# A change to a kernel

A Trainium2 kernel in Tile. Each change is traced through the code before it is run; then its result is given, and at the end why.

## The inputs

From the reference program:

~~~python
kernel_name = 'mk_macaron_d2_jaxref_r8_6e0142'
~~~

The reference program's inputs, by name, type and shape:

~~~text
L0_attn_x: float32 [8, 256, 128]
L0_attn_ln_gamma: float32 [128]
L0_attn_ln_beta: float32 [128]
L0_attn_w_qkv: float32 [128, 3072]
L0_attn_w_out: float32 [1024, 128]
L0_attn_b_out: float32 [128]
L0_ffn_ew: float32 [6, 3]
L0_ffn_act_w: float32 [6]
L0_ffn_We: float32 [20, 128, 128]
L0_ffn_be: float32 [20, 128]
L0_ffn_Wq: float32 [6, 128, 128]
L0_ffn_Wk: float32 [6, 128, 128]
L0_ffn_Wv: float32 [6, 128, 128]
L0_ffn_Wo: float32 [6, 128, 128]
L0_ffn_ln_g: float32 [128]
L0_ffn_ln_b: float32 [128]
L1_attn_in_proj_w: float32 [512, 128]
L1_attn_conv1d_w: float32 [256, 1, 4]
L1_attn_conv1d_bias: float32 [256]
L1_attn_x_proj_w: float32 [96, 256]
L1_attn_dt_proj_w: float32 [256, 64]
L1_attn_dt_proj_b: float32 [256]
L1_attn_A_log: float32 [256, 16]
L1_attn_D: float32 [256]
L1_attn_conv1db_w: float32 [256, 1, 4]
L1_attn_conv1db_bias: float32 [256]
L1_attn_x_projb_w: float32 [96, 256]
L1_attn_dt_projb_w: float32 [256, 64]
L1_attn_dt_projb_b: float32 [256]
L1_attn_A_b_log: float32 [256, 16]
L1_attn_D_b: float32 [256]
L1_attn_out_proj_w: float32 [128, 256]
L1_attn_fft_conv_w: float32 [512, 512, 5]
L1_attn_fft_conv_b: float32 [512]
L1_ffn_gate_w: float32 [128, 8]
L1_ffn_w1: float32 [8, 128, 64]
L1_ffn_w2: float32 [8, 64, 128]
L1_ffn_w3: float32 [8, 128, 64]
~~~

## The kernel

This version passes the check below. Parts that the changes do not touch are left out, as marked.

~~~python
from contextlib import ExitStack
import numpy as np
import concourse.bass as bass
import concourse.tile as tile
from concourse import mybir
from concourse._compat import with_exitstack
from concourse.masks import make_identity
F32 = mybir.dt.float32
BF16 = mybir.dt.bfloat16
AF = mybir.ActivationFunctionType
ALU = mybir.AluOpType
AX = mybir.AxisListType
PSUM = bass.MemoryType.PSUM
P = 128
B, S, D = 8, 256, 128
CT = 512
NCH = B * S // CT
NT = CT // P
NODES = 6
FH, FD = 8, 16
CELL = []
_first = 0
# ... lines 23 to 32 left out
AH, AD = 16, 64
NG = AH // 4
E, EH = 8, 64
DI, DS, DR, K = 256, 16, 64, 4
COLS = {}
# ... lines 38 to 56 left out
NCOLS = _at
def psum(ctx, tc):
    return ctx.enter_context(tc.tile_pool(name="ps", bufs=2, space=PSUM, reuse_waits="tile"))
def ln_stats(nc, pool, nhalf, src, eps):
    n = src.shape[1]
    st = pool.tile([P, n, 6], F32, tag="ln_st", name="ln_st", bufs=2)
    mv = pool.tile([P, n, 2], F32, tag="ln_mv", name="ln_mv", bufs=2)
    for i in range(n):
        nc.vector.bn_stats(st[:, i, :], src[:, i, :])
        nc.vector.bn_aggr(mv[:, i, :], st[:, i, :])
    ve = pool.tile([P, n], F32, tag="ln_ve", name="ln_ve", bufs=2)
    nc.gpsimd.tensor_scalar(ve, mv[:, :, 1], float(eps), None, ALU.add)
    rs = pool.tile([P, n], F32, tag="ln_rs", name="ln_rs", bufs=2)
    nc.gpsimd.tensor_tensor(rs, ve, nhalf[:, 0:n], ALU.pow)
    return mv, rs
def ln_apply(nc, src, dst, mv, rs):
    for i in range(src.shape[1]):
        nc.vector.tensor_scalar(
            dst[:, i, :], src[:, i, :], mv[:, i, 0:1], rs[:, i : i + 1], ALU.subtract, ALU.mult
        )
def layernorm(nc, pool, nhalf, src, dst, eps):
    ln_apply(nc, src, dst, *ln_stats(nc, pool, nhalf, src, eps))
def to_features(nc, ps, ident, src, dst, scale=None, bias=None):
    pt = ps.tile([P, CT], F32, tag="p", name="pt")
    for t in range(NT):
        nc.tensor.transpose(pt[:, t * P : (t + 1) * P], src[:, t, :], ident)
    if scale is None:
        nc.scalar.copy(dst, pt)
    else:
        nc.scalar.activation(dst, pt, AF.Identity, scale=scale, bias=bias)
def ffn_weights(nc, tc, cpool, ident, cols, ins):
    w = {}
    w["qk"] = cpool.tile([P, NODES, 2, P], F32, name="w_qk")
    w["v"] = cpool.tile([P, NODES, P], F32, name="w_v")
    w["res"] = cpool.tile([P, NODES, P], F32, name="w_res")
    w["o"] = cpool.tile([P, NODES, P], F32, name="w_o")
    w["bqk"] = cpool.tile([P, NODES, 2, 2], F32, name="b_qk")
    w["bres"] = cpool.tile([P, NODES], F32, name="b_res")
    w["bres_row"] = cpool.tile([P, P], F32, name="b_res_row")
    w["g"] = cpool.tile([P, P], F32, name="ln_g_row")
    w["b"] = cpool.tile([P, P], F32, name="ln_b_row")
    ew, act = cols[:, COLS["ew"]], cols[:, COLS["act_w"]]
    be = cols[:, COLS["be"]]
    def row(dst, col, scale):
        pr = ps.tile([P, P], F32, tag="p", name="pr")
        nc.tensor.matmul(pr, col.to_broadcast([P, P]), ident, start=True, stop=True)
        nc.vector.tensor_scalar(dst, pr, scale, None, ALU.mult)
    mask = cpool.tile([P, 2], F32, name="head_rows")
    ones = cpool.tile([P, 2], F32, name="ones_rows")
    for g in range(2):
        nc.vector.tensor_reduce(
            mask[:, g : g + 1],
            ident.rearrange("p (j s d) -> p s j d", s=2, d=FD)[:, g],
            AX.XY,
            ALU.add,
        )
        nc.vector.reduce_sum(ones[:, g : g + 1], ident[:, FD * (1 - g) :: 32], axis=AX.X)
    w["mask"] = mask
    with ExitStack() as ctx:
        ps = psum(ctx, tc)
        row(w["g"], cols[:, COLS["ln_g"]], 0.5)
        row(w["b"], cols[:, COLS["ln_b"]], 0.5)
        raw = ctx.enter_context(tc.tile_pool(name="ffn_raw", bufs=1))
        weT = raw.tile([P, NODES, 3, P], F32, name="weT")
        wqk = raw.tile([P, NODES, 2, P], F32, name="wqk_raw")
        wv = raw.tile([P, NODES, P], F32, name="wv_raw")
        wres = raw.tile([P, NODES, P], F32, name="wres_raw")
        wo = raw.tile([P, NODES, P], F32, name="wo_raw")
        nc.sync.dma_start(out=weT, in_=ins["ffn_weT"])
        nc.scalar.dma_start(out=wqk, in_=ins["ffn_wqk"])
        nc.sync.dma_start(out=wv, in_=ins["ffn_wv"])
        nc.scalar.dma_start(out=wres, in_=ins["ffn_weq"])
        nc.sync.dma_start(out=wo, in_=ins["ffn_wo"])
        for c in range(NODES):
            pb = ps.tile([P, 2], F32, tag="c", bufs=1, name="pb")
            for i in range(2):
                e = ew[:, 3 * c + i : 3 * c + i + 1]
                pw = ps.tile([P, P], F32, tag="p", name="pw")
                nc.tensor.matmul(pw, weT[:, c, i, :], wqk[:, c, i, :], start=True, stop=True)
                nc.vector.tensor_scalar(w["qk"][:, c, i, :], pw, e, None, ALU.mult)
                nc.tensor.matmul(
                    pb[:, i : i + 1],
# ... lines 139 to 143 left out
            pw = ps.tile([P, P], F32, tag="p", name="pw")
# ... lines 145 to 148 left out
            for i in range(2):
                e = ew[:, 3 * c + i : 3 * c + i + 1]
                for g in range(2):
# ... lines 152 to 155 left out
                    if i == 1:
                        nc.vector.tensor_tensor(dst, dst, ones[:, g : g + 1], ALU.add)
            nc.vector.tensor_scalar(
                w["res"][:, c, :], wres[:, c, :], ew[:, 3 * c : 3 * c + 1], None, ALU.mult
            )
            nc.vector.tensor_scalar(w["o"][:, c], wo[:, c], act[:, c : c + 1], None, ALU.mult)
            pv = ps.tile([P, 2], F32, tag="p", name="pv")
# ... lines 163 to 165 left out
            bv = raw.tile([P, 1], F32, tag="bv", name="bv", bufs=2)
# ... lines 167 to 171 left out
            )
            nc.vector.tensor_tensor(bres, bres, pv[:, 1:2], ALU.add)
        row(w["bres_row"], w["bres"][:, NODES - 1 : NODES], 1.0)
    return w
def ffn(nc, tc, ident, nhalf, x, w):
    with ExitStack() as ctx:
        ps = psum(ctx, tc)
        pool = ctx.enter_context(tc.tile_pool(name="ffn", bufs=2))
        shifts = []
        for i in range(3):
            z = pool.tile([P, 2, 2, P], F32, name=f"negmax{i}", bufs=1)
            nc.gpsimd.memset(z, 0.0)
            shifts.append(z)
        vas = []
        for i in range(4):
            v = pool.tile([P, 2, FH, 2 * FD], F32, name=f"va{i}", bufs=1)
            nc.gpsimd.memset(v[:, :, :, FD:], 1.0)
            vas.append(v)
        node = [{} for _ in range(NCH)]
        items = [(c, ch, b) for c in range(NODES) for ch in range(NCH) for b in range(2)]
        N = len(items)
        state = [{} for _ in items]
        def start(ch):
            stats = ln_stats(nc, pool, nhalf, x[ch], 1e-5)
            yield
            xn = pool.tile([P, NT, D], F32, tag="xn", name="xn")
            ln_apply(nc, x[ch], xn, *stats)
            yield
            n0 = pool.tile([P, CT], F32, name=f"node_{ch}_in", bufs=1)
            to_features(nc, ps, ident, xn, n0)
            node[ch][-1] = n0
        def pair(first, second):
            pp = ps.tile([P, 2, S], F32, tag="p", name="pp")
            reads = [f(*a, pp[:, i, :]) for i, (f, *a) in enumerate((first, second))]
            for read in reads:
                if read is not None:
                    read()
        def project(n, i, pp):
            if not 0 <= n < N:
                return
            c, ch, b = items[n]
            src = node[ch][CELL[c][1][i]][:, b * S : (b + 1) * S]
            if i < 2:
                nc.tensor.matmul(pp, w["qk"][:, c, i, :], src, start=True, stop=True)
                t = pool.tile([P, 2, S], F32, tag=f"qk{i}", name=f"qk{i}", bufs=4)
                state[n][i] = t
                def read():
                    for g in range(2):
                        nc.scalar.activation(
                            t[:, g, :],
                            pp,
                            AF.Identity,
                            scale=w["mask"][:, g : g + 1],
                            bias=w["bqk"][:, c, i, g : g + 1],
                        )
                return read
            pp = pp.rearrange("p (t h d) -> p t h d", t=2, d=FD)
            for t in range(2):
                nc.tensor.matmul(
# ... lines 231 to 236 left out
            va = vas[n % 4]
            state[n][2] = va
            return lambda: nc.scalar.copy(va[:, :, :, 0:FD], pp)
        def scores(a, b, g, ja, jb):
            todo = []
            for n, j0 in ((b, jb), (a, ja)):
                if not 0 <= n < N:
                    continue
                st = state[n]
                sc = ps.tile([P, 2, 2, S], F32, tag="s", bufs=3, name="sc")
                lhs, rhs = (st[0], st[1]) if n == a else (st[1], st["qa"])
                todo.append((n, j0, sc, lhs, rhs))
            for t in range(2):
                for _, j0, sc, lhs, rhs in todo:
                    for j in range(2):
                        r = slice(32 * (j0 + j), 32 * (j0 + j) + 32)
                        nc.tensor.matmul(
                            sc[:, j, t, :],
                            lhs[r, g, t * P : (t + 1) * P],
                            rhs[r, g, :],
                            start=True,
                            stop=True,
                        )
            for n, j0, sc, _, _ in todo:
                if n == a:
                    sh = state[n].setdefault("sh", shifts[n % 3])
                    to = sh[:, g, :, :].rearrange("p q (j d) -> p j q d", d=32)
                    nc.vector.tensor_reduce(
                        to[:, j0 : j0 + 2, :, FD * (1 - g)], sc, AX.X, ALU.max, negate=True
                    )
                else:
                    ex = pool.tile([P, 2, 2, S], F32, tag="ex", name="ex", bufs=8)
                    nc.scalar.activation(ex, sc, AF.Exp, scale=FD**-0.5)
                    for j in range(2):
                        state[n]["ex", g, j0 + j] = ex[:, j]
        def shift(n, g, pm):
            if not 0 <= n < N:
                return
            st = state[n]
            for qt in range(2):
                nc.tensor.transpose(pm[:, qt * P : (qt + 1) * P], st["sh"][:, g, qt, :], ident)
            if g == 0:
                st["qa"] = pool.tile([P, 2, S], F32, tag="qa", name="qa", bufs=3)
            return lambda: nc.vector.tensor_tensor(
                st["qa"][:, g, :], st[0][:, g, :], pm, ALU.add
            )
        def values(n):
            if not 0 <= n < N:
                return
            st = state[n]
            pc = ps.tile([P, 2, S], F32, tag="p", name="pc")
            for g in range(2):
                for kt in range(2):
                    for j in range(4):
                        nc.tensor.matmul(
                            pc[32 * j : 32 * j + 32, g, :],
                            st[2][:, kt, 2 * j + g, :],
                            st["ex", g, j][:, kt, :],
                            start=(kt == 0),
                            stop=(kt == 1),
                        )
            st["pc"] = pc
        def divide(n, part):
            if not 0 <= n < N:
                return
            st = state[n]
            if part == 0:
                st["tp"] = tp = pool.tile([P, 2, 8, 32], F32, tag="tp", name="tp")
                nc.vector.transpose(
                    tp.rearrange("p g b r -> p (g b r)"), st["pc"].rearrange("p g q -> p (g q)")
                )
                return
            tp = st["tp"]
            rec = pool.tile([P, 2, 8, 1], F32, tag="rec", name="rec")
            nc.vector.reciprocal(rec, tp[:, :, :, FD : FD + 1])
            cn = pool.tile([P, 8, 2, FD], F32, tag="cn", name="cn")
            nc.vector.tensor_tensor(
                cn.rearrange("p b g d -> p g b d"),
                tp[:, :, :, 0:FD],
                rec.to_broadcast([P, 2, 8, FD]),
                ALU.mult,
            )
            st["ctx"] = pool.tile([P, S], F32, tag="ctxT", name="ctxT")
            nc.vector.transpose(st["ctx"], cn.rearrange("p b g d -> p (b g d)"))
        def output(n, pn):
            if not 0 <= n < N:
                return
            c, ch, b = items[n]
            t0 = b * S
            nq, cx = node[ch][CELL[c][1][0]], state[n]["ctx"]
            state[n].clear()
            if c < NODES - 1:
                nc.tensor.matmul(pn, w["res"][:, c, :], nq[:, t0 : t0 + S], start=True, stop=False)
                nc.tensor.matmul(pn, w["o"][:, c, :], cx, start=False, stop=True)
                if b == 0:
                    node[ch][c] = pool.tile([P, CT], F32, name=f"node_{ch}_{c}", bufs=1)
                to = node[ch][c][:, t0 : t0 + S]
                return lambda: nc.scalar.activation(
                    to, pn, AF.Identity, bias=w["bres"][:, c : c + 1]
                )
            pn = pn.rearrange("p (t d) -> p t d", t=2)
            for t in range(2):
                ts = slice(t * P, (t + 1) * P)
                nc.tensor.matmul(
                    pn[:, t, :],
# ... lines 342 to 347 left out
            y = pool.tile([P, 2, D], F32, tag="y", name="y")
            def read():
                nc.vector.tensor_tensor(y, pn, bcast(w["bres_row"], 2), ALU.add)
                last.append((y, x[ch][:, 2 * b : 2 * b + 2, :], ln_stats(nc, pool, nhalf, y, 1e-6)))
            return read
        last = []
        def close():
            while last:
                y, xs, stats = last.pop(0)
                yn = pool.tile([P, 2, D], F32, tag="yn", name="yn")
                ln_apply(nc, y, yn, *stats)
                nc.gpsimd.tensor_tensor(yn, yn, bcast(w["g"], 2), ALU.mult)
                nc.gpsimd.tensor_tensor(xs, xs, bcast(w["b"], 2), ALU.add)
                nc.gpsimd.tensor_tensor(xs, xs, yn, ALU.add)
        starts = [start(ch) for ch in range(NCH)]
        for _ in starts[0]:
            pass
        ordered = {mybir.EngineType.PE, mybir.EngineType.DVE, mybir.EngineType.Activation}
        with tc.manual_schedule(engines=ordered):
            for i in range(-2, N + 3):
                for ch in range(1, NCH):
                    if 2 * ch - 5 <= i:
                        next(starts[ch], None)
                scores(i + 1, i, 0, 0, 2)
                pair((shift, i, 1), (project, i + 2, 0))
                scores(i + 1, i, 0, 2, 0)
                close()
                divide(i - 2, 1)
                values(i - 1)
                scores(i + 1, i, 1, 0, 2)
                divide(i - 1, 0)
                pair((project, i + 2, 1), (shift, i + 1, 0))
                scores(i + 1, i, 1, 2, 0)
                pair((project, i + 1, 2), (output, i - 2))
            close()
def bcast(row, n):
    return row.rearrange("p (o m) -> p o m", o=1).to_broadcast([P, n, row.shape[1]])
def attention(nc, tc, ident, nhalf, x, cols, w):
    with ExitStack() as ctx:
        pool = ctx.enter_context(tc.tile_pool(name="attn", bufs=2))
        ps = psum(ctx, tc)
        sel = pool.tile([P, P], F32, name="sel", bufs=1)
# ... lines 390 to 392 left out
        ones = pool.tile([P, 32], F32, name="ones", bufs=1)
        nc.gpsimd.memset(ones, 1.0)
        shifts = []
        for i in range(3):
            z = pool.tile([P, 2, P], F32, name=f"anegmax{i}", bufs=1)
            nc.gpsimd.memset(z, 0.0)
            shifts.append(z)
        pr = ps.tile([P, P], F32, tag="p", name="pr")
        nc.tensor.matmul(
            pr, cols[:, COLS["b_out"]].to_broadcast([P, P]), ident, start=True, stop=True
        )
        brow = pool.tile([P, P], F32, name="brow", bufs=1)
        nc.vector.tensor_copy(brow, pr)
        items = [(ch, g, b) for ch in range(NCH) for g in range(NG) for b in range(2)]
        N = len(items)
        state = [{} for _ in items]
        chunks = [{} for _ in range(NCH)]
        roped = {}
        def start(ch):
            xn = pool.tile([P, NT, D], F32, tag="xn", name="xn")
            xm = pool.tile([P, NT, D], F32, tag="xm", name="xm")
# ... lines 414 to 422 left out
            xT = pool.tile([P, CT], F32, tag="xT", name="xT")
            to_features(
                nc, ps, ident, xm, xT, scale=cols[:, COLS["gamma"]], bias=cols[:, COLS["beta"]]
            )
            nc.gpsimd.tensor_tensor(x[ch], x[ch], bcast(brow, NT), ALU.add)
            chunks[ch]["xT"] = xT
            chunks[ch]["va"] = pool.tile([P, NT, 2, CT], F32, tag="va", name="va")
        def project(ch, i):
            if not (0 <= ch < NCH and 0 <= i < 2 * NT):
                return
            i, t = i // NT, i % NT
            pv = ps.tile([P, CT], F32, tag="p", name="pv")
# ... lines 435 to 442 left out
        def rope(n, i, half):
            if not 0 <= 2 * n < N:
                return
            ch, g, _ = items[2 * n]
            pp = ps.tile([P, 2, S], F32, tag="p", name="pp")
            nc.tensor.matmul(
                pp, w["qk"[i]][:, g, half, :], chunks[ch]["xT"], start=True, stop=True
            )
            cs = roped.setdefault((n, i), [])
            for name in ("cos", "sin"):
                t = pool.tile([P, 2, S], F32, tag=f"rope{name}", name=f"rope{name}", bufs=3)
                nc.vector.tensor_tensor(t, pp, bcast(w[name], 2), ALU.mult)
                cs.append(t)
            if half == 0:
                return
            c0, s0, c1, s1 = cs
            t = pool.tile([P, 2, 2, S], F32, tag=f"rot{i}", name=f"rot{i}", bufs=3)
            nc.gpsimd.tensor_tensor(t[:, 0], c0, s1, ALU.subtract)
            nc.gpsimd.tensor_tensor(t[:, 1], c1, s0, ALU.add)
            roped[n, i] = t
        def scores(n, shifted):
            if not 0 <= n < N:
                return
            st = state[n]
            q, k = (roped[n // 2, i][:, :, items[n][2], :] for i in range(2))
            lhs, rhs = (k, q) if shifted else (q, k)
            sc = [ps.tile([P, 2, 2, S], F32, tag="s", bufs=3, name="sc") for _ in range(2)]
            for t in range(2):
                for part in range(3 if shifted else 2):
                    for j in range(4):
                        r = slice(32 * j, 32 * j + 32)
                        nc.tensor.matmul(
                            sc[j // 2][:, j % 2, t, :],
                            lhs[r, part, t * P : (t + 1) * P] if part < 2 else sel[r, :],
                            rhs[r, part, :] if part < 2 else st["nm"][r, :],
                            start=(part == 0),
                            stop=(part == (2 if shifted else 1)),
                        )
            for i in range(2):
                if shifted:
                    ex = pool.tile([P, 2, 2, S], F32, tag="ex", name="ex", bufs=4)
                    nc.scalar.activation(ex, sc[i], AF.Exp, scale=AD**-0.5)
                    for j in range(2):
                        st["ex", 2 * i + j] = ex[:, j]
                else:
                    sh = st.setdefault("sh", shifts[n % 3])
                    to = sh.rearrange("p q (j d) -> p j q d", d=32)
                    nc.vector.tensor_reduce(
                        to[:, 2 * i : 2 * i + 2, :, 0], sc[i], AX.X, ALU.max, negate=True
                    )
        def shift(n):
            if not 0 <= n < N:
                return
            pm = ps.tile([P, S], F32, tag="p", name="pm")
            for qt in range(2):
                nc.tensor.transpose(pm[:, qt * P : (qt + 1) * P], state[n]["sh"][:, qt, :], ident)
            nm = pool.tile([P, S], F32, tag="nm", name="nm")
            nc.scalar.copy(nm, pm)
            state[n]["nm"] = nm
        def values(n):
            if not 0 <= n < N:
                return
            st = state[n]
            ch, g, b = items[n]
            va = chunks[ch]["va"]
            pc = ps.tile([P, 2, S], F32, tag="p", name="pc")
            pl = ps.tile([P, S], F32, tag="p", name="pl")
            for part, dst in ((0, pc[:, 0, :]), (1, pc[:, 1, :]), (2, pl)):
                for kt in range(2):
                    for j in range(4):
                        at = (4 * g + j) * AD % CT + 32 * part
                        v = va[:, 2 * b + kt, g // 2, at : at + 32] if part < 2 else ones
                        nc.tensor.matmul(
                            dst[32 * j : 32 * j + 32, :],
                            v,
                            st["ex", j][:, kt, :],
                            start=(kt == 0),
                            stop=(kt == 1),
                        )
            st["tp"] = tp = pool.tile([P, 2, 8, 32], F32, tag="tp", name="tp")
            nc.vector.transpose(
                tp.rearrange("p a b r -> p (a b r)"), pc.rearrange("p a q -> p (a q)")
            )
            st["tl"] = tl = pool.tile([P, 8, 32], F32, tag="tl", name="tl")
            nc.vector.transpose(tl.rearrange("p b r -> p (b r)"), pl)
        def divide(n, part):
            if not 0 <= n < N:
                return
            st = state[n]
            tp = st["tp"]
            if part == 0:
                rec = pool.tile([P, 8, 1], F32, tag="rec", name="rec")
                nc.vector.reciprocal(rec, st["tl"][:, :, 0:1])
                for half in range(2):
                    nc.vector.tensor_tensor(
                        tp[:, half], tp[:, half], rec.to_broadcast([P, 8, 32]), ALU.mult
                    )
                return
            ch, g, b = items[n]
            if b == 0 and g == 0:
                chunks[ch]["ct"] = [
                    pool.tile([P, NG, 2, S], F32, tag=f"ct{i}", name=f"ct{i}") for i in range(2)
                ]
            ct = chunks[ch]["ct"][b]
            nc.vector.transpose(
                ct[:, g].rearrange("p a q -> p (a q)"), tp.rearrange("p a b r -> p (a b r)")
            )
            st.clear()
        def output(n):
# ... lines 552 to 555 left out
            po = ps.tile([P, 2, D], F32, tag="p", name="po")
# ... lines 557 to 567 left out
        per = 2 * NG
        starts = [start(ch) for ch in range(NCH)]
        for _ in starts[0]:
# ... lines 571 to 587 left out
NF = 7 + 132
def experts_and_mixer(nc, tc, ident, nhalf, x, cols, ins, w, store):
# ... lines 590 to 593 left out
    UNITS, LOW = 32, DR + 2 * DS
    with ExitStack() as ctx:
        pool = ctx.enter_context(tc.tile_pool(name="mamba", bufs=1))
        ps = psum(ctx, tc)
        A = pool.tile([P, 2, 2, 4, 4], F32, name="A")
# ... lines 599 to 601 left out
        xT = pool.tile([P, 2, S + 6], F32, name="xT")
# ... lines 603 to 609 left out
        before, after = {}, {}
        def at(slot, f, *a, last=False):
            (after if last else before).setdefault(slot, []).append(lambda: f(*a))
        def bank(shape):
            return ps.tile(shape, F32, tag="p", bufs=1, name="p")
# ... lines 615 to 629 left out
        def transform():
# ... lines 631 to 640 left out
            fold["fw"] = fw = pool.tile([P, 2, 6, D], F32, tag="t3", name="fw")
# ... lines 642 to 644 left out
        def fetch(tap):
            if tap is None:
                fold["FA"] = pool.tile([P, 2, 2 * S], F32, tag="mag", name="s_FA")
                nc.sync.dma_start(out=fold["FA"], in_=ins["s_FA"])
                fold["in_x"] = pool.tile([P, 2, D], F32, tag="mix0", name="s_in_x")
                nc.sync.dma_start(out=fold["in_x"], in_=ins["s_in_x"])
                return
            fold[tap] = pool.tile([P, 4, 2 * DI], F32, tag="f8", name="s_fft", bufs=2)
            nc.sync.dma_start(out=fold[tap], in_=ins["s_fft"][:, tap])
        def conv_weights(tap, i):
# ... lines 655 to 665 left out
            elif tap < 2:
                fold["first", i] = pool.tile([P, 2 * DI], F32, tag="sq", name="first", bufs=2)
# ... lines 668 to 672 left out
        def standard(src, dst, stats):
            rs, shift = stats
            for i in range(src.shape[1]):
                nc.scalar.activation(
                    dst[:, i, :],
                    src[:, i, :],
                    AF.Identity,
                    scale=rs[:, i : i + 1],
                    bias=shift[:, i : i + 1],
                )
        def statistics(src):
            mv, rs = ln_stats(nc, pool, nhalf, src, 1e-5)
            shift = pool.tile([P, src.shape[1]], F32, tag="ln_shift", name="ln_shift", bufs=2)
            nc.gpsimd.tensor_tensor(shift, mv[:, :, 0], rs, ALU.mult)
            nc.gpsimd.tensor_scalar(shift, shift, -1.0, None, ALU.mult)
            return rs, shift
        class Experts:
            def __init__(self, store=None):
                self.store = store
                self.chunks = [{} for _ in range(NCH)]
                self.tiles = [{} for _ in range(NCH * NT)]
            def early(self, n):
# ... lines 695 to 700 left out
                elif i == 1:
                    both = pool.tile([P, 2, CT], F32, tag="dA", name="xn_xT", bufs=4)
# ... lines 703 to 707 left out
            def late(self, n):
# ... lines 709 to 717 left out
                elif i == 2:
# ... lines 719 to 727 left out
                    nmax = pool.tile([P, NT, 1], F32, tag="nmax", name="nmax")
                    nc.vector.tensor_reduce(nmax, pg, AX.X, ALU.max)
                    got["eg"] = eg = pool.tile([P, NT, E], F32, tag="eg", name="eg")
                    nc.vector.tensor_tensor(eg, pg, nmax.to_broadcast([P, NT, E]), ALU.subtract)
                    nc.scalar.activation(eg, eg, AF.Exp)
            def gates(self, got):
                eg = got["eg"]
                den = pool.tile([P, NT, 1], F32, tag="den", name="den")
                nc.vector.tensor_reduce(den, eg, AX.X, ALU.add)
                nc.vector.reciprocal(den, den)
                sc = pool.tile([P, NT, 2 * E], F32, tag="sc", name="sc")
                nc.gpsimd.memset(sc[:, :, E:], -1.0)
                nc.vector.tensor_tensor(sc[:, :, 0:E], eg, den.to_broadcast([P, NT, E]), ALU.mult)
                best = pool.tile([P, NT, 8], F32, tag="best", name="best")
# ... lines 742 to 744 left out
                mark = pool.tile([P, NT, 2 * E], F32, tag="mark", name="mark")
                for t in range(NT):
                    nc.vector.match_replace(mark[:, t, :], best[:, t, :], sc[:, t, :], -2.0)
                got["gate"] = gate = pool.tile([P, NT, E, 1], F32, tag="gate", name="gate", bufs=2)
# ... lines 749 to 751 left out
            def hidden(self, n):
# ... lines 753 to 755 left out
                ph = ps.tile([P, 2, E, EH], F32, tag="u", name="ph")
# ... lines 757 to 760 left out
                h = pool.tile([P, 2, E, EH], F32, tag="h", name="hid", bufs=2)
                gate = got["gate"][:, t : t + 1, :, :].to_broadcast([P, 2, E, EH])
                nc.vector.tensor_tensor(h, ph, gate, ALU.mult)
                both = pool.tile([P, 2, 4, P], F32, tag="hc", name="sg_hT", bufs=4)
# ... lines 765 to 767 left out
                self.tiles[n]["both"] = both
            def turn(self, n, pa):
                if not 0 <= n < NCH * NT:
                    return
                both = self.tiles[n]["both"]
                for k in range(4):
                    nc.tensor.transpose(pa[:, 0, k * P : (k + 1) * P], both[:, 0, k, :], ident)
                nc.scalar.copy(both[:, 1].rearrange("p k l -> p (k l)"), pa[:, 0, :])
            def close(self, n, pa):
                if not 0 <= n < NCH * NT:
                    return
                c, t = n // NT, n % NT
                hT = self.tiles[n]["both"][:, 1]
                for k in range(4):
                    nc.tensor.matmul(
                        pa[:, 1, 0:D], hT[:, k, :], w["w2"][:, k, :], start=(k == 0), stop=(k == 3)
                    )
                xt = x[c][:, t, :]
                nc.vector.scalar_tensor_tensor(xt, pa[:, 1, 0:D], 0.5, xt, ALU.mult, ALU.add)
                self.tiles[n].clear()
                if t == NT - 1 and self.store is not None:
                    self.store(c)
            def step(self, n):
                self.early(n)
                self.hidden(n)
                if 0 <= n - 1 < NCH * NT or 0 <= n - 2 < NCH * NT:
                    pa = ps.tile([P, 2, CT], F32, tag="a", bufs=1, name="pa")
                    self.close(n - 2, pa)
                    self.turn(n - 1, pa)
                self.late(n)
        def normalize(ch, part):
            got = gots[ch]
            h = part % 2
            xh = x[ch][:, 2 * h : 2 * h + 2, :]
            if part < 2:
                got["stats", h] = statistics(xh)
                return
            if h == 0:
                got["xn"] = pool.tile([P, NT, D], F32, tag="xn", name="xn")
            standard(xh, got["xn"][:, 2 * h : 2 * h + 2, :], got["stats", h])
        def features(ch):
            pt = bank([P, 2, S])
            for t in range(NT):
                nc.tensor.transpose(
                    pt[:, t // 2, t % 2 * P : (t % 2 + 1) * P], gots[ch]["xn"][:, t, :], ident
                )
            nc.scalar.copy(xTm, pt)
        def gate(ch, t):
            got = gots[ch]
            if t == 0:
                got["sz"] = pool.tile([P, 2, CT], F32, tag="sz", name="sz", bufs=3)
            pz = bank([P, 2, S])
            nc.tensor.matmul(
                pz, w["inT"][:, DI + t * P : DI + (t + 1) * P], xTm, start=True, stop=True
            )
            nc.scalar.copy(got["sz"][:, t, :], pz.rearrange("p b l -> p (b l)"))
        def convolve(ch, t, r):
            got = gots[ch]
            if r == 0:
                got["u", t] = pool.tile([P, 2, CT], F32, tag=f"u{t}", name=f"u{t}", bufs=1 + t)
# ... lines 828 to 839 left out
        def exponentials():
            nc.scalar.preload_act_table_set("natural_log_exp_and_others")
        def silu(*tiles):
            for f in tiles:
                v, bias = f()
                if bias is None:
                    nc.scalar.activation(v, v, AF.Silu)
                else:
                    nc.scalar.activation(v, v, AF.Silu, bias=bias)
            exponentials()
        def ranks(ch, r):
            got = gots[ch]
            if r == 0:
                got["low"] = pool.tile([LOW, 2, CT], F32, tag="low", name="low")
            px = bank([P, CT])[0:LOW, :]
            for t in range(2):
                nc.tensor.matmul(
                    px, w["xproj"][:, r, t, :], got["u", t][:, r, :], start=(t == 0), stop=(t == 1)
                )
            nc.scalar.copy(got["low"][:, r, :], px)
        def rows(ch, r, k):
            got = gots[ch]
            name = "BC"[k]
            got[name, r] = to = pool.tile([P, CT], F32, tag=f"{name}{r}", name=f"{name}{r}")
            n = DR + DS * k
            for d in range(P // DS):
                nc.sync.dma_start(out=to[DS * d : DS * (d + 1)], in_=got["low"][n : n + DS, r, :])
        def steps(ch, t, r):
            got = gots[ch]
            if r == 0:
                got["dl", t] = pool.tile([P, 2, CT], F32, tag=f"dl{t}", name=f"dl{t}")
                got["ab"] = pool.tile([P, 2, CT], F32, tag="ab", name="ab")
# ... lines 872 to 882 left out
        def softplus(ch):
            ab = gots[ch]["ab"]
            nc.scalar.activation(ab, ab, AF.Exp, scale=-1.0)
            nc.scalar.activation(ab, ab, AF.Ln, bias=1.0)
        def delta(ch, t, part):
# ... lines 888 to 893 left out
            du = pool.tile([P, 2, CT], F32, tag=f"du{t}", name=f"du{t}")
# ... lines 895 to 900 left out
        def unit(n):
            s = n % UNITS
            return n // UNITS, s // 16, s // 8 % 2, s // 2 % 4, s % 2
        units = [{} for _ in range(NCH * UNITS)]
        N = len(units)
        def spread(n, m):
            todo = []
            if 0 <= n < N:
                ch, t, r, i, jp = unit(n)
                pU = ps.tile([P, 2, CT], F32, tag="u", name="pU")
                todo.append((pU, gots[ch]["du", t][:, r, :], i, 2 * (1 - jp)))
                units[n]["dB"] = pU
            if 0 <= m < N:
                ch, t, r, i, jp = unit(m)
                pA = ps.tile([P, 2, CT], F32, tag="a", bufs=1, name="pA")
# ... lines 916 to 922 left out
            if 0 <= m < N:
                ch, t, r, i, jp = unit(m)
                dA = pool.tile([P, 2, CT], F32, tag="dA", name="dA", bufs=4)
# ... lines 926 to 931 left out
        def feed(n):
            if not 0 <= n < N:
                return
            ch, t, r, i, jp = unit(n)
            dB = units[n]["dB"]
            nc.vector.tensor_tensor(dB, dB, bcast(gots[ch]["B", r], 2), ALU.mult)
        def scan(n):
            if not 0 <= n < N:
                return
            ch, t, r, i, jp = unit(n)
            st = units[n]
            h = pool.tile([P, 2, CT], F32, tag="h", name="h", bufs=2)
            hf, af, bf = (v.rearrange("p t l -> p (t l)") for v in (h, st["dA"], st["dB"]))
            if r == 1:
                hf, af, bf = (v[:, ::-1] for v in (hf, af, bf))
            nc.vector.tensor_tensor_scan(hf, af, bf, 0.0, ALU.mult, ALU.add)
            st["hc"] = hc = pool.tile([P, 2, CT], F32, tag="hc", name="hc", bufs=4)
            nc.gpsimd.tensor_tensor(hc, h, bcast(gots[ch]["C", r], 2), ALU.mult)
        def skip(ch, t, r):
            got = gots[ch]
            if r == 0:
                got["y", t] = ps.tile([P, CT], F32, tag="y", bufs=1, name="py")
            nc.tensor.matmul(
                got["y", t], w["D"][:, 2 * r + t, :], got["u", t][:, r, :], start=(r == 0), stop=False
            )
# ... lines 957 to 970 left out
        def frequencies(ch, b):
            got = gots[ch]
            if b == 0:
                got["xe"] = pool.tile([P, 2, 2, NF], F32, tag="xe", name="xe")
            pf = bank([P, 2, NF])
            for lt in range(2):
                nc.tensor.matmul(
                    pf, got["xn"][:, 2 * b + lt, :], w["FT"][:, lt, :], start=(lt == 0), stop=(lt == 1)
                )
            nc.scalar.copy(got["xe"][:, :, b, :], pf)
        def pairs(ch, o):
            got = gots[ch]
            M = NF - 4
            if o == 1:
                got["sd"] = pool.tile([P, 2, 2, 2, 2, M], F32, tag="f8", name="sd", bufs=2)
            lo, hi = (got["xe"][:, :, :, v : v + M] for v in (2 - o, 2 + o))
            for k, op in enumerate((ALU.add, ALU.subtract)):
                nc.gpsimd.tensor_tensor(got["sd"][:, k, o - 1], hi, lo, op)
        def mix(ch, co, odd):
            got = gots[ch]
            M = NF - 4
# ... lines 992 to 1001 left out
            got["mix", odd] = m = pool.tile([P, 2, M], F32, tag=f"mix{odd}", name=f"mix{odd}")
            nc.scalar.copy(m, pm)
        def mirror(ch, co):
            got = gots[ch]
            if co == 0:
                got["sc"] = pool.tile([P, 4, 2, S], F32, tag="f8", name="fsc", bufs=2)
            sc = got["sc"][:, co]
            e, o = got["mix", 0], got["mix", 1]
            nc.gpsimd.tensor_tensor(sc[:, :, 0:3], e[:, :, 0:3], o[:, :, 0:3], ALU.add)
            nc.gpsimd.tensor_tensor(sc[:, :, 3:129], e[:, :, 9:135], o[:, :, 9:135], ALU.add)
            nc.gpsimd.tensor_tensor(
                sc[:, :, 255:128:-1], e[:, :, 7:134], o[:, :, 7:134], ALU.subtract
            )
        def halves(ch, k):
            got = gots[ch]
            if k == 0:
                got["sp"] = pool.tile([P, 2, 2, 2, S], F32, tag="f8", name="sp", bufs=2)
            v = got["sc"].rearrange("p (c t) b l -> p t c b l", t=2)
            nc.gpsimd.tensor_tensor(
                got["sp"][:, k], v[:, 0], v[:, 1], (ALU.add, ALU.subtract)[k]
            )
        def product(dst, re, im, e):
            nc.tensor.matmul(dst, re, w["G"][:, e, 0, :], start=True, stop=False)
            nc.tensor.matmul(dst, im, w["G"][:, e, 1, :], start=False, stop=True)
        def over_channels(ch, b, kt):
            got = gots[ch]
            if b == kt == 0:
                got["t3"] = pool.tile([P, 2, 4, 2 * S], F32, tag="t3", name="t3")
            p3 = bank([P, 2, S])
            ks = slice(kt * P, (kt + 1) * P)
            for e in range(2):
                product(p3[:, e, :], got["sp"][:, e, 0, b, ks], got["sp"][:, e, 1, b, ks], e)
            nc.scalar.copy(got["t3"][:, b, kt, :], p3.rearrange("p e c -> p (e c)"))
        def folds(ch, b, k):
            t3 = gots[ch]["t3"][:, b]
            nc.gpsimd.tensor_tensor(
                t3[:, 2 + k, :], t3[:, 0, :], t3[:, 1, :], (ALU.add, ALU.subtract)[k]
            )
        def over_tokens(ch, b, e):
            got = gots[ch]
            if b == e == 0:
                got["mag"] = pool.tile([P, 2, 2, S], F32, tag="mag", name="mag")
# ... lines 1044 to 1047 left out
            sq = pool.tile([P, 2, 2, P], F32, tag="sq", name="sq", bufs=2)
# ... lines 1049 to 1055 left out
        def magnitude(ch):
            nc.scalar.activation(gots[ch]["mag"], gots[ch]["mag"], AF.Sqrt)
            exponentials()
        def largest(ch):
            got = gots[ch]
            got["z"] = z = pool.tile([P, 4], F32, tag="zmax", name="zmax", bufs=2)
            nc.vector.tensor_reduce(
                z, got["sz"].rearrange("p t (b l) -> p (t b) l", b=2), AX.X, ALU.max
            )
            got["za"] = za = pool.tile([P, 4], F32, tag="za", name="za", bufs=2)
            nc.vector.scalar_tensor_tensor(za, z, -1.0, z, ALU.mult, ALU.max)
        def moments(ch, t):
            got = gots[ch]
            if t == 0:
                got["mv"] = pool.tile([P, 4, 2], F32, tag="f_mv", name="f_mv")
            st = pool.tile([P, 2, 6], F32, tag="f_st", name="f_st", bufs=2)
# ... lines 1072 to 1078 left out
            z2 = pool.tile([P, 4], F32, tag="z2", name="z2")
            nc.gpsimd.tensor_tensor(z2, z, z, ALU.mult)
            ve = pool.tile([P, 4], F32, tag="f_ve", name="f_ve")
            nc.gpsimd.tensor_tensor(ve, z2, mv[:, :, 1], ALU.mult)
            nc.gpsimd.tensor_scalar(ve, ve, 1e-5, None, ALU.add)
            got["rs"] = rs = pool.tile([P, 4], F32, tag="f_rs", name="f_rs")
            nc.gpsimd.tensor_tensor(rs, ve, nhalf[:, 0:4], ALU.pow)
            nc.gpsimd.tensor_tensor(rs, rs, got["za"], ALU.mult)
            got["shift"] = shift = pool.tile([P, 4], F32, tag="f_shift", name="f_shift")
            nc.gpsimd.tensor_tensor(shift, mv[:, :, 0], rs, ALU.mult)
            nc.gpsimd.tensor_scalar(shift, shift, -1.0, None, ALU.mult)
        def whiten(ch, t):
            got = gots[ch]
            for b in range(2):
                i = 2 * t + b
                m = got["mag"][:, t, b, :]
                nc.scalar.activation(
                    m,
                    m,
                    AF.Identity,
                    scale=got["rs"][:, i : i + 1],
                    bias=got["shift"][:, i : i + 1],
                )
        def weigh(ch, t):
            sz = gots[ch]["sz"][:, t, :]
            nc.vector.tensor_tensor(sz, gots[ch]["y", t], sz, ALU.mult)
        def join(ch):
            got = gots[ch]
            nc.gpsimd.tensor_tensor(
                got["sz"], got["sz"], got["mag"].rearrange("p t b l -> p t (b l)"), ALU.add
            )
        def output(ch):
# ... lines 1111 to 1121 left out
            o = pool.tile([P, NT, D], F32, tag="sq", name="o", bufs=2)
            nc.scalar.copy(o, po)
            nc.gpsimd.tensor_tensor(x[ch], x[ch], o, ALU.add)
        def u_of(ch, t):
            return lambda: (gots[ch]["u", t], None)
        def sz_of(ch):
            return lambda: (gots[ch]["sz"], None)
        def sc_of(ch, co):
            return lambda: (gots[ch]["sc"][:, co], fft_b[:, co : co + 1])
# ... lines 1131 to 1145 left out
        for ch in range(NCH):
# ... lines 1147 to 1236 left out
SHAPES = {
# ... lines 1238 to 1267 left out
def tile_kernel(ctx: ExitStack, tc: tile.TileContext, ins, out):
    nc = tc.nc
    cpool = ctx.enter_context(tc.tile_pool(name="const", bufs=1))
    def load(pool, names, prefix):
        got = {}
        for i, name in enumerate(names):
            src = ins[prefix + name]
            got[name] = pool.tile(list(src.shape), F32, name=prefix + name)
            (nc.sync, nc.scalar)[i % 2].dma_start(out=got[name], in_=src)
        return got
    x = []
    for ch in range(NCH):
        t = cpool.tile([P, NT, D], F32, name=f"x{ch}")
        nc.sync.dma_start(out=t, in_=ins["x"][:, ch * NT : (ch + 1) * NT, :])
        x.append(t)
    cols = cpool.tile([P, NCOLS], F32, name="cols")
    nc.scalar.dma_start(out=cols, in_=ins["cols"])
    ident = cpool.tile([P, P], F32, name="ident")
    make_identity(nc, ident)
    nhalf = cpool.tile([P, NT], F32, name="nhalf")
    nc.gpsimd.memset(nhalf, -0.5)
    w_moe = load(cpool, ("gate", "w1", "w3", "w2"), "m_")
    def store(ch):
        nc.sync.dma_start(out=out[:, ch * NT : (ch + 1) * NT, :], in_=x[ch])
    with tc.tile_pool(name="w_ffn", bufs=1) as fp:
        w_ffn = ffn_weights(nc, tc, fp, ident, cols, ins)
        with tc.tile_pool(name="w_attn", bufs=1) as wp:
# ... lines 1295 to 1298 left out
    with tc.tile_pool(name="w_mixer", bufs=1) as wp:
        w = load(wp, ("inT", "xproj", "dtT", "outT", "FT", "G", "sel", "ysel"), "s_")
        w["conv"] = wp.tile([P, 2, 5, 2 * DI], F32, name="w_conv")
        w["inK"] = wp.tile([P, 2, 2, K, P], F32, name="w_inK")
        w["D"] = wp.tile([P, 4, P], F32, name="w_D")
# ... lines 1304 to 1306 left out
    def tiles(a):
        return np.moveaxis(a.reshape(-1, P, *a.shape[1:]), 0, 1)
# ... lines 1309 to 1322 left out
    for at, name in ((0, "q"), (n, "k")):
# ... lines 1324 to 1339 left out
    def both(name, other):
        return i["L1_attn_" + name], i["L1_attn_" + other]
# ... lines 1342 to 1367 left out
    def put(name, v):
        cols[:, COLS[name]] = v.reshape(v.shape[0], -1)
# ... lines 1370 to 1387 left out
def kernel(**inputs):
# ... lines 1389 to 1393 left out
    for name, shape in SHAPES.items():
        assert arrays[name].shape == shape, (name, arrays[name].shape)
        ins[name] = nc.dram_tensor(name, list(shape), F32, kind="ExternalInput").ap()
    out = nc.dram_tensor("out", [P, NCH * NT, D], F32, kind="ExternalOutput").ap()
# ... lines 1398 to 1400 left out
    got = np.moveaxis(r.results[0]["out"], 0, 1)
    return np.ascontiguousarray(got).reshape(B, S, D)
~~~

## The check

Each version is built for the chip and then run in the instruction-level simulator with its race detector on. The run must end, and the outputs must be finite and agree with the reference within bounds. A version can fail by a data race, a semaphore race, a deadlock, NaN or inf, wrong values, a read of memory that it has not written, or a refusal by the build. The simulator fills memory that was never written with NaN and refuses most reads of bytes that still belong to an earlier tile. Tile gives a tile its slot at its first write; tiles of one tag take their slots in the order in which the code first writes them, while other ready work may be reordered; a deadlock over slots is found when the kernel is built.

## Change 1, to the kernel above

~~~diff
--- before.py
+++ after.py
@@ -179,7 +179,7 @@
         pool = ctx.enter_context(tc.tile_pool(name="ffn", bufs=2))
         shifts = []
         for i in range(3):
-            z = pool.tile([P, 2, 2, P], F32, name=f"negmax{i}", bufs=1)
+            z = pool.tile([P, 2, 32], F32, name=f"negmax{i}", bufs=1)
             nc.gpsimd.memset(z, 0.0)
             shifts.append(z)
         vas = []
@@ -213,7 +213,7 @@
             src = node[ch][CELL[c][1][i]][:, b * S : (b + 1) * S]
             if i < 2:
                 nc.tensor.matmul(pp, w["qk"][:, c, i, :], src, start=True, stop=True)
-                t = pool.tile([P, 2, S], F32, tag=f"qk{i}", name=f"qk{i}", bufs=4)
+                t = pool.tile([P, 2, S], F32, tag=f"qk{i}", name=f"qk{i}", bufs=5)
                 state[n][i] = t
                 def read():
                     for g in range(2):
@@ -239,63 +239,59 @@
             return lambda: nc.scalar.copy(va[:, :, :, 0:FD], pp)
         def scores(a, b, g, ja, jb):
             todo = []
-            for n, j0 in ((b, jb), (a, ja)):
-                if not 0 <= n < N:
-                    continue
-                st = state[n]
-                sc = ps.tile([P, 2, 2, S], F32, tag="s", bufs=3, name="sc")
-                lhs, rhs = (st[0], st[1]) if n == a else (st[1], st["qa"])
-                todo.append((n, j0, sc, lhs, rhs))
+            for j in range(2):
+                for n, j0 in ((b, jb), (a, ja)):
+                    if not 0 <= n < N:
+                        continue
+                    st = state[n]
+                    sc = ps.tile([P, 2, S], F32, tag="s", bufs=6, name="sc")
+                    lhs, rhs = (st[0], st[1]) if n == a else (st[1], st[0])
+                    r = slice(32 * (j0 + j), 32 * (j0 + j) + 32)
+                    todo.append((n, j0 + j, sc, lhs[r, g], rhs[r, g]))
             for t in range(2):
-                for _, j0, sc, lhs, rhs in todo:
-                    for j in range(2):
-                        r = slice(32 * (j0 + j), 32 * (j0 + j) + 32)
-                        nc.tensor.matmul(
-                            sc[:, j, t, :],
-                            lhs[r, g, t * P : (t + 1) * P],
-                            rhs[r, g, :],
-                            start=True,
-                            stop=True,
-                        )
-            for n, j0, sc, _, _ in todo:
+                for _, _, sc, lhs, rhs in todo:
+                    nc.tensor.matmul(
+                        sc[:, t, :], lhs[:, t * P : (t + 1) * P], rhs, start=True, stop=True
+                    )
+            for n, j, sc, _, _ in todo:
                 if n == a:
                     sh = state[n].setdefault("sh", shifts[n % 3])
-                    to = sh[:, g, :, :].rearrange("p q (j d) -> p j q d", d=32)
                     nc.vector.tensor_reduce(
-                        to[:, j0 : j0 + 2, :, FD * (1 - g)], sc, AX.X, ALU.max, negate=True
+                        sh[:, :, 4 * g + j], sc, AX.X, ALU.max, negate=True
                     )
                 else:
-                    ex = pool.tile([P, 2, 2, S], F32, tag="ex", name="ex", bufs=8)
+                    ex = pool.tile([P, 2, S], F32, tag="ex", name="ex", bufs=16)
                     nc.scalar.activation(ex, sc, AF.Exp, scale=FD**-0.5)
-                    for j in range(2):
-                        state[n]["ex", g, j0 + j] = ex[:, j]
-        def shift(n, g, pm):
+                    state[n]["ex", g, j] = ex
+        def shift(n):
             if not 0 <= n < N:
                 return
             st = state[n]
-            for qt in range(2):
-                nc.tensor.transpose(pm[:, qt * P : (qt + 1) * P], st["sh"][:, g, qt, :], ident)
+            turned = pool.tile([P, 2, 32], F32, tag="turned", name="turned", bufs=2)
+            nc.vector.transpose(
+                turned.rearrange("p t r -> p (t r)"), st["sh"].rearrange("p t c -> p (t c)")
+            )
+            for g in range(2):
+                to = st[0][FD * (1 - g) :: 32, g, :].rearrange("p (t b r) -> p b t r", b=4, r=32)
+                for b in range(4):
+                    nc.sync.dma_start(
+                        out=to[:, b], in_=turned[32 * b + 4 * g : 32 * b + 4 * g + 4]
+                    )
+        def values(n, g):
+            if not 0 <= n < N:
+                return
+            st = state[n]
             if g == 0:
-                st["qa"] = pool.tile([P, 2, S], F32, tag="qa", name="qa", bufs=3)
-            return lambda: nc.vector.tensor_tensor(
-                st["qa"][:, g, :], st[0][:, g, :], pm, ALU.add
-            )
-        def values(n):
-            if not 0 <= n < N:
-                return
-            st = state[n]
-            pc = ps.tile([P, 2, S], F32, tag="p", name="pc")
-            for g in range(2):
-                for kt in range(2):
-                    for j in range(4):
-                        nc.tensor.matmul(
-                            pc[32 * j : 32 * j + 32, g, :],
-                            st[2][:, kt, 2 * j + g, :],
-                            st["ex", g, j][:, kt, :],
-                            start=(kt == 0),
-                            stop=(kt == 1),
-                        )
-            st["pc"] = pc
+                st["pc"] = ps.tile([P, 2, S], F32, tag="p", name="pc")
+            for kt in range(2):
+                for j in range(4):
+                    nc.tensor.matmul(
+                        st["pc"][32 * j : 32 * j + 32, g, :],
+                        st[2][:, kt, 2 * j + g, :],
+                        st["ex", g, j][:, kt, :],
+                        start=(kt == 0),
+                        stop=(kt == 1),
+                    )
         def divide(n, part):
             if not 0 <= n < N:
                 return
@@ -364,21 +360,22 @@
             pass
         ordered = {mybir.EngineType.PE, mybir.EngineType.DVE, mybir.EngineType.Activation}
         with tc.manual_schedule(engines=ordered):
-            for i in range(-2, N + 3):
+            for i in range(-3, N + 3):
                 for ch in range(1, NCH):
-                    if 2 * ch - 5 <= i:
+                    if 2 * ch - 6 <= i:
                         next(starts[ch], None)
-                scores(i + 1, i, 0, 0, 2)
-                pair((shift, i, 1), (project, i + 2, 0))
-                scores(i + 1, i, 0, 2, 0)
+                shift(i + 1)
+                scores(i + 2, i, 0, 0, 2)
                 close()
                 divide(i - 2, 1)
-                values(i - 1)
-                scores(i + 1, i, 1, 0, 2)
+                pair((project, i + 3, 0), (project, i + 1, 2))
+                scores(i + 2, i, 0, 2, 0)
+                values(i - 1, 0)
+                scores(i + 2, i, 1, 0, 2)
+                values(i - 1, 1)
                 divide(i - 1, 0)
-                pair((project, i + 2, 1), (shift, i + 1, 0))
-                scores(i + 1, i, 1, 2, 0)
-                pair((project, i + 1, 2), (output, i - 2))
+                scores(i + 2, i, 1, 2, 0)
+                pair((project, i + 3, 1), (output, i - 2))
             close()
 def bcast(row, n):
     return row.rearrange("p (o m) -> p o m", o=1).to_broadcast([P, n, row.shape[1]])
~~~

### Trace

1. The hunks, in order.
- `negmax{i}` shrinks from `[P,2,2,P]` to `[P,2,32]`.
- Tags `qk0` and `qk1` go from 4 to 5 slots.
- `scores`: each `sc` is one PSUM bank `[P,2,S]`, tag "s", `bufs=6`; the second pass takes `st[0]` in place of `qa`; maxima go to column `4*g+j`; `ex` is halved, `bufs=16`.
- `shift`: the PE transposes and the `qa` add are removed; a DVE transpose into `turned` and 8 sync DMAs into `st[0]` are added.
- `values` is split by `g`; `pc` (tag "p") is made at `g == 0`.
- Schedule: starts at -3, new lags, new pairs.

2. PSUM space. `sc` is 2×256×4 = 2048 B, one bank; six of them plus two "p" slots make 8 banks. Before it was 3×2 + 2 = 8. It fits exactly.

3. Row tiles and banks. The Trainium skill, "PSUM — Partial Sum Buffer", states that different row tiles must not write one bank at the same time. In `scores(i+2, i, 0, 0, 2)` the list is (b, j=2), (a, 0), (b, 3), (a, 1): rows 64, 0, 96, 32. Each entry has its own `sc` tile, and both `t` halves of a tile come from the same row slice `r`. No bank sees two row tiles.

4. Can "s" deadlock? One call takes four of six slots. The third tile of the next call needs a slot that an earlier call's tile has left, and that tile's reader (`activation` or `tensor_reduce`) was issued in that earlier call. Those readers wait on earlier matmuls and, for the `Exp`, on an `ex` slot, for the `tensor_reduce`, on earlier accesses to its `shifts[n % 3]` tile. The wait points backwards.

5. Tag "p", two slots, per iteration: pp1 (`project` q, `project` v), `pc`, pp2 (`project` k, `output`).
- pp1's reads are issued inside `pair`.
- `pc` is written by `values(i-1,0)` and `values(i-1,1)` and read by `divide(i-1,0)`. Between them only `scores` runs, which uses "s".
- pp2 waits for pp1's slot; the next pp1 waits for `divide(i-1,0)`; the next `pc` waits for pp2's reads. All were issued earlier.
- `pt` from `start` is taken at the top of an iteration and read at once by `nc.scalar.copy`.
No cycle forms. In `pc`, group `g=0` ends before `start=True` of `g=1` clears the bank's bits; the data of `g=0` stays and is never accumulated onto again.

6. SBUF tag lifetimes.
- `qk0` of item n: written in iteration n-3, last read in the final `scores` of iteration n. When q(i+3) is written, q(i) to q(i+2) are live: four of five slots.
- `qk1` of n: written at the end of n-3, after the last read of k(i): again at most four.
- `ex`: 8 tiles per item. `ex[0,2]`, `ex[0,3]` of item n+1 take the slots of item n-1, last read by `values(n-1, ·)` in iteration n. The reads of all eight lie in iteration n, so 16 slots suffice.
- `vas[n % 4]`: written in n-1, read in n+1, rewritten in n+3.
- `shifts[n % 3]`: written in n-2, read by `shift` at the top of n-1, rewritten in n+1.
Growth is two slots of 2 KiB; `qa` (6 KiB) and about 5 KiB of `negmax` go. Space shrinks.

7. First trips. `next(starts[ch])` fires from `i = 2ch-6`. For ch=1 that is -4, but the loop starts at -3, so the three steps run at -3, -2, -1. `node[1][-1]` is first needed by `project(2, 0)` at i=-1, after the loop top of that iteration. ch=2: steps at -2, -1, 0, needed for n=4 at i=1. ch=3: steps 0, 1, 2, needed at i=3. At i=-2, `scores(0, -2, …)` reads `st[0]`, `st[1]` of item 0, both set at i=-3. Last trip: N=48, i=50 gives `output(48)`, skipped; `output(47)` runs at i=49 and `close()` follows.

8. Is a previous node written before it is projected? Items are 8 apart per node. `output(n-8)` is in pp2 of iteration n-6; q of n is projected in n-3. `node[ch][c]` exists by then, and the half `b` that is read is written. `CELL` is left out; a source can only be an earlier node.

9. Contents of `turned`. `sh[p, t, 4g+j]` is minus the maximum for query `t*128+p`, head (g, j); `sc` as `[P,2,S]` reduces to `[P,2]`, matching `sh[:, :, col]`. Columns 8 to 31 keep the `memset` zeros. The Trainium skill, "VectorE: DVE Perf Modes", gives the DVE transpose as 32×32 blocks, so `turned[32b+c, t, r] = sh[32b+r, t, c]`. All 128×64 elements are written. All four calls of iteration n-2 cover g∈{0,1}, j∈{0..3}, columns 0 to 7, before `shift(n)`.

10. The DMA mapping. The source is partitions `32b+4g` to `32b+4g+3`, shape `[4,2,32]`. The destination for g=0 is partitions 16, 48, 80, 112; for g=1 it is 0, 32, 64, 96. `(t b r)` gives column `t*128 + 32b + r`, the query index. Partition `32j + 16(1-g)` is the row where `ones[:, g]` is 1 (`ident[:, FD*(1-g)::32]`), added to the k bias under `if i == 1`. In q that row is scaled by `mask`=0; the q bias line there is left out. The old code added the shift onto that row, and a constant per query cancels in the softmax either way. Values agree.

11. Is the destination a legal operand? `st[0][16::32, g, :]` steps 32 partitions in dim 0. The Trainium skill, "DMA: Bandwidth & Descriptors", warns about later dims that step partitions or run past the row; here the later dims are steps 128 and 1 within a 512-element row, and the partition comes from dim 0. The one-row step rule is written for compute engines. Whether the builder takes a DMA dim 0 of step 32 is not settled by the printed lines; this stays open. Dtype is fp32 on both sides, so no cast is needed on the sync queue. Each DMA has 8 runs of 128 B.

12. Ordering around the DMAs. They write `st[0]` after the first-pass matmuls of n-2 read it and before the second pass of iteration n. Both are tracked accesses to a pool tile, and Tile emits the waits. The eight DMAs hit disjoint bytes: `b` picks columns, `g` picks the half, so their completion order is immaterial. `turned` has two slots; the DVE transpose of n+2 waits for the DMAs of n, which wait on PE work from earlier iterations. The removed `qa` add took only its own waits with it. The DVE neighbours of the transpose are reduces with a single input.

13. Weighing. Slots, banks, lags and indices all close on printed lines, and no fault is certain. The riskiest new access is the DMA into `st[0][FD * (1 - g) :: 32, g, :]`; its mapping is closed by the rearrange `p (t b r) -> p b t r` against the block transpose, its order by the tile dependencies. The residual risk is a refusal of the stepped partition operand. The forecast is a pass.

Verdict before the run: it passes the check (chance of passing: 77 in 100).

### Result

The version passed the check. It also gave the right result on a Trainium2 chip.

## Why change 1 passed

A near version failed with a data race:

~~~text
PsumBankConflict: PSUM bank conflict (core 0): PE WRITE(sc_396) and the earlier PE WRITE(sc_396) both use PSUM bank 2, partitions 0-31, and nothing orders them: the earlier instruction is PE instruction #52 and engine PE is only synchronized with PE instructions through #51. PSUM collision: two Tensor Engine matmuls from different row tiles (stationary operands at SBUF partitions 0 and 32, tiling mode 32x128) write the same PSUM bank quadrant (partitions 0-127 and 0-127) without ordering. The PE array runs different row tiles of one tiling mode concurrently; on trn2 this is NRT error 1004 (PSUM_COLLISION) at 4 or more fp32 columns per matmul and silently wrong sums at 1-2 columns.
[cut]
~~~

From that version to this one (the hunks that bear on the fault; one other is left out):

~~~diff
--- before.py
+++ after.py
@@ -240,33 +240,28 @@
         def scores(a, b, g, ja, jb):
             todo = []
-            for n, j0 in ((b, jb), (a, ja)):
-                if not 0 <= n < N:
-                    continue
-                st = state[n]
-                todo.append((n, j0, (st[0], st[1]) if n == a else (st[1], st[0])))
-                if n == b:
-                    ex = pool.tile([P, 2, 2, S], F32, tag="ex", name="ex", bufs=8)
-                    st["ex", g, jb // 2] = ex
-            got = []
+            for j in range(2):
+                for n, j0 in ((b, jb), (a, ja)):
+                    if not 0 <= n < N:
+                        continue
+                    st = state[n]
+                    sc = ps.tile([P, 2, S], F32, tag="s", bufs=6, name="sc")
+                    lhs, rhs = (st[0], st[1]) if n == a else (st[1], st[0])
+                    r = slice(32 * (j0 + j), 32 * (j0 + j) + 32)
+                    todo.append((n, j0 + j, sc, lhs[r, g], rhs[r, g]))
             for t in range(2):
-                for n, j0, (lhs, rhs) in todo:
-                    sc = ps.tile([P, 2, S], F32, tag="s", bufs=6, name="sc")
-                    got.append((n, t, sc))
-                    for j in range(2):
-                        r = slice(32 * (j0 + j), 32 * (j0 + j) + 32)
-                        nc.tensor.matmul(
-                            sc[:, j, :],
-                            lhs[r, g, t * P : (t + 1) * P],
-                            rhs[r, g, :],
-                            start=True,
-                            stop=True,
-                        )
-            for n, t, sc in got:
+                for _, _, sc, lhs, rhs in todo:
+                    nc.tensor.matmul(
+                        sc[:, t, :], lhs[:, t * P : (t + 1) * P], rhs, start=True, stop=True
+                    )
+            for n, j, sc, _, _ in todo:
                 if n == a:
                     sh = state[n].setdefault("sh", shifts[n % 3])
-                    to = sh[:, t, 4 * g + ja : 4 * g + ja + 2]
-                    nc.vector.tensor_reduce(to, sc, AX.X, ALU.max, negate=True)
+                    nc.vector.tensor_reduce(
+                        sh[:, :, 4 * g + j], sc, AX.X, ALU.max, negate=True
+                    )
                 else:
-                    nc.scalar.activation(ex[:, t], sc, AF.Exp, scale=FD**-0.5)
+                    ex = pool.tile([P, 2, S], F32, tag="ex", name="ex", bufs=16)
+                    nc.scalar.activation(ex, sc, AF.Exp, scale=FD**-0.5)
+                    state[n]["ex", g, j] = ex
         def shift(n):
             if not 0 <= n < N:
~~~

The change most easily breaks in `scores`, where `sc` shrinks to `[P, 2, S]`: 2×256×4 = 2048 B, one PSUM bank. The deciding rule is in the Trainium skill, "PSUM — Partial Sum Buffer", and the message agrees with it: matmuls from different row tiles must not write one bank at the same time.

This version takes `sc` inside `for j in range(2)` and binds it to `lhs[r, g], rhs[r, g]`. The two writes `sc[:, t, :]` then share one row slice, and each of the four row tiles of a call has its own bank.

The near version took `sc` per `t` and wrote `sc[:, j, :]` for both `j`, so one bank received rows `32 * j0` and `32 * (j0 + 1)`. The message shows that pair: two PE writes to `sc_396`, bank 2, stationary operands at partitions 0 and 32, which is `j0 = 0`, with nothing ordering them.

The kernel before the change also wrote both `j` into one tile, but that tile was `[P, 2, 2, S]`, two banks, and `sc[:, j, t, :]` gave each `j` its own bank.

Six "s" banks plus two "p" banks make eight. The chip run gave the right result.

The trace in hindsight. The forecast was right. Step 3 decided it: each `sc` is written from one row slice `r`.

Step 6 is incomplete at "Growth is two slots of 2 KiB": the new `turned` adds 2×256 = 512 B; the space still shrinks. Step 12 is false at "reduces with a single input": in the first trips `start` issues `ln_stats` and `ln_apply` just before `shift`, and for the last node `output` issues a `tensor_tensor` and `ln_stats` there.

The result settles step 11's doubt: the DMA stepping 32 partitions builds and runs. Steps 8 and 10 rested on left-out lines (`CELL`, the bias).

To carry over. When a change reshapes a PSUM tile written by 32-row matmuls, compute its bytes per partition and list, for each 2 KiB bank, the row slice of every matmul that writes it; an index that used to select a bank may now select only columns within one.
